# A change to a kernel

A Trainium2 kernel in Tile for eight cores. Each change is traced through the code before it is run; then its result is given, and at the end why.

## The reference

~~~python
import numpy as np
import jax
import jax.numpy as jnp
def _softmax(x, axis=-1):
    return jax.nn.softmax(x, axis=axis)
def _gelu(x):
    return jax.nn.gelu(x, approximate=True)
def _silu(x):
    return jax.nn.silu(x)
def _sigmoid(x):
    return jax.nn.sigmoid(x)
def _layernorm(x, axis=-1, eps=1e-05):
    m = jnp.mean(x, axis=axis, keepdims=True)
    v = jnp.var(x, axis=axis, keepdims=True)
    return (x - m) / jnp.sqrt(v + eps)
def _scatter_add(tgt, idx, src, axis=0):
    return tgt.at[idx].add(src)
def _segment_sum(src, seg, n):
    return jax.ops.segment_sum(src, seg, n)
kernel_name = 'mk_seq_preln_d1_jaxref_r8_412ad1'
def setup_float32(seed: int=0):
    np.random.seed(seed)
    _w = jnp.asarray
    def _L0_attn_setup():
        import jax, jax.numpy as jnp
        import numpy as np
        HIDDEN = 256
        N_HEADS = 16
        HEAD_DIM = HIDDEN // N_HEADS
        def rotate_half(x):
            x1, x2 = jnp.split(x, 2, axis=-1)
            return jnp.concatenate([-x2, x1], axis=-1)
        key = jax.random.key(0)
        k0, k1, k2, k3, k4 = jax.random.split(key, 5)
        B, S = (1, 256)
        scale = 1.0 / np.sqrt(HIDDEN)
        return {'hidden_states': jax.random.normal(k0, (B, S, HIDDEN), dtype=jnp.float32), 'Wq': jax.random.normal(k1, (HIDDEN, HIDDEN), dtype=jnp.float32) * scale, 'Wk': jax.random.normal(k2, (HIDDEN, HIDDEN), dtype=jnp.float32) * scale, 'Wv': jax.random.normal(k3, (HIDDEN, HIDDEN), dtype=jnp.float32) * scale, 'Wo': jax.random.normal(k4, (HIDDEN, HIDDEN), dtype=jnp.float32) * scale, 'gate': jnp.zeros((1, N_HEADS, 1, 1), dtype=jnp.float32)}
    _L0_attn_in = _L0_attn_setup()
    def _L0_ffn_setup():
        import jax, jax.numpy as jnp
        import numpy as np
        B, S, H, F, E, K = (2, 128, 256, 688, 8, 2)
        key = jax.random.key(0)
        k0, k1, k2, k3, k4 = jax.random.split(key, 5)
        x = jax.random.normal(k0, (B, S, H), dtype=jnp.float32)
        router_w = jax.random.normal(k1, (E, H), dtype=jnp.float32) * 0.02
        gate_w = jax.random.normal(k2, (E, F, H), dtype=jnp.float32) * 0.02
        up_w = jax.random.normal(k3, (E, F, H), dtype=jnp.float32) * 0.02
        down_w = jax.random.normal(k4, (E, H, F), dtype=jnp.float32) * 0.02
        return {'x': x, 'router_w': router_w, 'gate_w': gate_w, 'up_w': up_w, 'down_w': down_w}
    _L0_ffn_in = _L0_ffn_setup()
    _d = {'L0_attn_hidden_states': _L0_attn_in['hidden_states'], 'L0_attn_Wq': _L0_attn_in['Wq'], 'L0_attn_Wk': _L0_attn_in['Wk'], 'L0_attn_Wv': _L0_attn_in['Wv'], 'L0_attn_Wo': _L0_attn_in['Wo'], 'L0_attn_gate': _L0_attn_in['gate'], 'L0_ffn_router_w': _L0_ffn_in['router_w'], 'L0_ffn_gate_w': _L0_ffn_in['gate_w'], 'L0_ffn_up_w': _L0_ffn_in['up_w'], 'L0_ffn_down_w': _L0_ffn_in['down_w']}
    _x0 = _d['L0_attn_hidden_states']
    _d['L0_attn_hidden_states'] = jax.random.normal(jax.random.fold_in(jax.random.key(0), 1), (1, 1024, 256), dtype=_x0.dtype)
    del _x0
    return _d
def reference_float32(L0_attn_hidden_states, L0_attn_Wq, L0_attn_Wk, L0_attn_Wv, L0_attn_Wo, L0_attn_gate, L0_ffn_router_w, L0_ffn_gate_w, L0_ffn_up_w, L0_ffn_down_w):
    def _L0_attn_ref(hidden_states, Wq, Wk, Wv, Wo, gate):
        import jax, jax.numpy as jnp
        import numpy as np
        HIDDEN = 256
        N_HEADS = 16
        HEAD_DIM = HIDDEN // N_HEADS
        def rotate_half(x):
            x1, x2 = jnp.split(x, 2, axis=-1)
            return jnp.concatenate([-x2, x1], axis=-1)
        B, S, H = hidden_states.shape
        q = hidden_states @ Wq.T
        k = hidden_states @ Wk.T
        v = hidden_states @ Wv.T
        inv_freq = 1.0 / 10000.0 ** (jnp.arange(0, H, 2, dtype=jnp.float32) / H)
        t = jnp.arange(S, dtype=jnp.float32)
        freqs = t[:, None] * inv_freq[None, :]
        emb = jnp.concatenate([freqs, freqs], axis=-1)[None]
        cos, sin = (jnp.cos(emb), jnp.sin(emb))
        q = q * cos + rotate_half(q) * sin
        k = k * cos + rotate_half(k) * sin
        def split_heads(x):
            return x.reshape(B, S, N_HEADS, HEAD_DIM).transpose(0, 2, 1, 3)
        q, k, v = (split_heads(q), split_heads(k), split_heads(v))
        k_feat = jax.nn.elu(k) + 1.0
        memory = jnp.einsum('bhsd,bhse->bhde', k_feat, v)
        norm_term = k_feat.sum(axis=2)
        q_feat = jax.nn.elu(q) + 1.0
        mem_out = jnp.einsum('bhsd,bhde->bhse', q_feat, memory)
        denom = jnp.einsum('bhsd,bhd->bhs', q_feat, norm_term)[..., None]
        mem_out = mem_out / denom
        scale = 1.0 / jnp.sqrt(jnp.float32(HEAD_DIM))
        scores = jnp.einsum('bhqd,bhkd->bhqk', q, k) * scale
        attn = jnp.einsum('bhqk,bhkd->bhqd', jax.nn.softmax(scores, axis=-1), v)
        g = jax.nn.sigmoid(gate)
        combined = g * mem_out + (1.0 - g) * attn
        combined = combined.transpose(0, 2, 1, 3).reshape(B, S, H)
        return combined @ Wo.T
    def _L0_ffn_ref(x, router_w, gate_w, up_w, down_w):
        import jax, jax.numpy as jnp
        import numpy as np
        B, S, H, F, E, K = (2, 128, 256, 688, 8, 2)
        b, s, h = x.shape
        xf = x.reshape(-1, h)
        logits = xf @ router_w.T
        top_v, top_i = jax.lax.top_k(logits, K)
        probs = jax.nn.softmax(top_v.astype(jnp.float32), axis=-1).astype(logits.dtype)
        combine = jnp.sum(jax.nn.one_hot(top_i, E, dtype=x.dtype) * probs[..., None], axis=1)
        g = jnp.einsum('th,efh->etf', xf, gate_w)
        u = jnp.einsum('th,efh->etf', xf, up_w)
        y = jnp.einsum('etf,ehf->eth', jax.nn.silu(g) * u, down_w)
        out = jnp.einsum('te,eth->th', combine, y)
        return out.reshape(b, s, h)
    x = L0_attn_hidden_states
    x = x + _L0_attn_ref(_layernorm(x, axis=-1), L0_attn_Wq, L0_attn_Wk, L0_attn_Wv, L0_attn_Wo, L0_attn_gate)
    x = x + _L0_ffn_ref(_layernorm(x, axis=-1), L0_ffn_router_w, L0_ffn_gate_w, L0_ffn_up_w, L0_ffn_down_w)
    return x
_drawn_inputs = setup_float32
def setup_float32(seed=0):
    import zlib
    import numpy as np
    out = dict(_drawn_inputs(seed))
    spreads = {'L0_attn_gate': (0.0, 0.8)}
    factors = {'L0_ffn_router_w': 3.276,
     'L0_ffn_gate_w': 2.879,
     'L0_ffn_up_w': 2.855,
     'L0_ffn_down_w': 2.86}
    for name, (base, spread) in spreads.items():
        noise = np.random.default_rng([zlib.crc32(name.encode()), seed]).standard_normal(out[name].shape)
        drawn = base * np.exp(spread * noise) if base else spread * noise
        out[name] = jnp.asarray(drawn.astype(out[name].dtype))
    for name, factor in factors.items():
        out[name] = (out[name] * factor).astype(out[name].dtype)
    return out
def setup_inputs():
    return {k: jnp.asarray(v).astype(jnp.bfloat16) for k, v in setup_float32(0).items()}
def reference(**inputs):
    out = reference_float32(**{k: v.astype(jnp.float32) for k, v in inputs.items()})
    return jax.tree.map(lambda v: v.astype(jnp.bfloat16), out)
~~~

## The kernel

This version passes the check below. Parts that the changes do not touch are left out, as marked.

~~~python
import ml_dtypes
import numpy as np
import concourse.bass as bass
import concourse.tile as tile
from concourse import mybir
F32 = mybir.dt.float32
BF = mybir.dt.bfloat16
ALU = mybir.AluOpType
AF = mybir.ActivationFunctionType
CORES = ("core_a", "core_b", "hbm")
GROUPS = [list(range(8))]
S, H, NH, HD, E, FF = 1024, 256, 16, 16, 8, 688
T = 128
NCH = 6
CH = [128] * 5 + [48]
CAP = 64
GU = 112
BOUND = 4.0 * 78.0
def input_shard_spec():
    return {
        "L0_attn_hidden_states": (None, CORES, None),
        "L0_ffn_gate_w": (CORES, None, None),
        "L0_ffn_up_w": (CORES, None, None),
        "L0_ffn_down_w": (CORES, None, None),
    }
def _rope_table():
    inv = (1.0 / np.float32(10000.0) ** (np.arange(0, H, 2, dtype=np.float32) / np.float32(H))).astype(np.float32)
    t = np.arange(S, dtype=np.float32)
    fr = (t[:, None] * inv[None, :]).astype(np.float32).astype(np.float64)
    c, s = np.cos(fr).T, np.sin(fr).T
    tab = np.stack([c, -s, s], axis=1)
    tab = tab.reshape(128, 3, 8, T).transpose(2, 0, 1, 3)
    return np.ascontiguousarray(tab).astype(ml_dtypes.bfloat16)
def _const_table():
    p = np.arange(128)
    ident = np.eye(128)
    mask8 = (p[:, None] // HD == np.arange(8)[None, :]).astype(np.float64)
    mask4 = ((p[:, None] // HD) % 4 == np.arange(4)[None, :]).astype(np.float64)
    z = np.zeros((128, 4))
    return np.concatenate([ident, mask8, mask4, z], axis=1).astype(ml_dtypes.bfloat16)
def _slot_table():
    p = np.arange(128)
    tri = (p[:, None] < p[None, :]).astype(np.float64) - 256.0 * np.eye(128)
    iota = np.broadcast_to(np.arange(CAP) - 256.0, (128, CAP))
    return np.concatenate([tri, iota], axis=1).astype(ml_dtypes.bfloat16)
def kernel(tc: tile.TileContext, ins: dict, outs: list) -> None:
    nc = tc.nc
# ... lines 48 to 52 left out
    with tc.sbuf_pool(name="sb", bufs=1) as sp, tc.sbuf_pool(name="wk", bufs=2) as wk, tc.psum_pool(name="ps", bufs=1) as pp:
        def mtile(name, shape=(128, 512), dt=F32):
            return pp.tile(list(shape), dt, tag="m", bufs=4, name=name)
        gw, uw, dw = ins["L0_ffn_gate_w"], ins["L0_ffn_up_w"], ins["L0_ffn_down_w"]
        wn = {n: sp.tile([128, 2, H], BF, name=f"wn_{n}") for n in "qkvo"}
        xt = sp.tile([128, H], BF, name="xt")
        cst = sp.tile([128, 144], BF, name="cst")
        rope = sp.tile([128, 3, T], BF, name="rope")
        gate = sp.tile([128, NH], BF, name="gate")
        gn = sp.tile([128, NCH, H], BF, name="gn")
        un = sp.tile([128, NCH, H], BF, name="un")
        dn = sp.tile([128, 2, FF], BF, name="dn")
        rw_n = sp.tile([8, H], BF, name="rw_n")
        slot = sp.tile([128, 128 + CAP], BF, name="slot")
        def wload(eng, n):
            eng.dma_start(out=wn[n][:], in_=ins[f"L0_attn_W{n}"].rearrange("(a p) h -> p a h", p=128))
        nc.scalar.dma_start(out=cst[:], in_=cst_d[:])
        nc.sync.dma_start(out=xt[:], in_=x_d[0])
        wload(nc.sync, "k")
        wload(nc.scalar, "q")
        wload(nc.scalar, "v")
        nc.scalar.dma_start(out=gate[:], in_=ins["L0_attn_gate"].rearrange("a h b c -> a (h b c)").to_broadcast([128, NH]))
        pid = nc.sync.partition_id()
        nc.sync.dma_start(out=rope[:], in_=rope_d[bass.ds(pid, 1)].rearrange("a p c t -> (a p) c t"))
# ... lines 77 to 82 left out
        def late_loads():
            nc.vector.memset(wn["o"][:, 0, 0:1], 0.0)
            for t_, d_ in ((gn, gw), (un, uw)):
                nc.sync.dma_start(out=t_[0:48, 5], in_=d_[0, 640:688])
            wload(nc.sync, "o")
            nc.sync.dma_start(out=rw_n[:], in_=ins["L0_ffn_router_w"][:, :])
            nc.sync.dma_start(out=slot[:], in_=slot_d[:])
        ident = cst[:, 0:128]
        mask8 = cst[:, 128:136]
        zz = sp.tile([128, 512], BF, name="zz")
        nc.vector.memset(zz[:], 0.0)
        mask = sp.tile([128, 4, T], BF, name="mask")
        tab = sp.tile([128, 4], F32, name="tab")
# ... lines 96 to 98 left out
        va = sp.tile([128, NH, 17], BF, name="va")
        nc.vector.memset(va[:, :, 16:17], 1.0)
        kt_all = [sp.tile([128, 8, T], BF, name=f"kt_all{j}") for j in range(2)]
        va_all = sp.tile([128, 8, NH * 17], BF, name="va_all")
        mb_all = sp.tile([128, 8, 38], BF, name="mb_all")
        pw = [4 * CH[c] + H for c in range(NCH - 1)] + [2 * GU + H]
        w_all = [sp.tile([128, 8, pw[c]], BF, name=f"w_all{c}") for c in range(NCH)]
        o_all = sp.tile([128, 8, H], BF, name="o_all")
        shared = [t[:] for t in kt_all + [va_all, mb_all] + w_all + [o_all]]
        def stats(src, tag, between=None):
            st = wk.tile([128, 6], F32, name=f"st{tag}")
            mv = wk.tile([128, 2], F32, name=f"mv{tag}")
            ve = wk.tile([128, 1], F32, name=f"ve{tag}")
            r = sp.tile([128, 1], F32, name=f"r{tag}")
            nc.vector.bn_stats(out=st[:], in_=src)
            nc.vector.bn_aggr(out=mv[:], in_=st[:])
            nc.vector.tensor_scalar(out=ve[:], in0=mv[:, 1:2], scalar1=1e-5, scalar2=None, op0=ALU.add)
            nc.gpsimd.tensor_tensor(out=r[:], in0=ve[:], in1=tab[:, 2:3], op=ALU.pow)
            return mv, r
        with tc.collective(replica_groups=GROUPS, shared_outs=shared, sems=11) as cc:
            sem_i = [0]
            def gather(dst, src):
                s = cc.sems[sem_i[0]]
                sem_i[0] += 1
                inc = cc.remote_dma_broadcast_einops(dst[:], src, remote_sem=s, repeat="R p f -> S p R f")
                cc.wait_inc(s, inc, acquire=[dst[:]])
            order = tc.manual_schedule(engines={mybir.EngineType.PE, mybir.EngineType.Activation, mybir.EngineType.DVE, mybir.EngineType.Pool})
            order.__enter__()
            xn = sp.tile([128, H], BF, name="xn")
            wbox = [mtile("wps")[:, 0:512]]
            def warm(n, cols=512):
                for _ in range(n):
                    nc.tensor.matmul(wbox[0][:, 0:cols], lhsT=zz[:, 0:128], rhs=zz[:, 0:cols], start=True, stop=True)
            mv1, r1 = stats(xt[:], "a")
            nc.vector.tensor_copy(mask[:], cst[:, 136:140].unsqueeze(2).to_broadcast([128, 4, T]))
            nc.vector.tensor_scalar(out=xn[:], in0=xt[:], scalar1=mv1[:, 0:1], scalar2=r1[:], op0=ALU.subtract, op1=ALU.mult)
            warm(6)
            wT = {}
            def wtrans(n, eng):
                ps = mtile(f"wt_{n}", (128, 1024), BF)
                for a in range(2):
                    for k in range(2):
                        nc.tensor.transpose(ps[:, k * 256 + a * 128 : k * 256 + a * 128 + 128], wn[n][:, a, k * 128 : (k + 1) * 128], ident)
                t = sp.tile([128, 2, H], BF, name=f"wT_{n}")
                nc.scalar.copy(t[:].rearrange("p k o -> p (k o)"), ps[:, 0:512])
                wT[n] = t
            wtrans("k", nc.scalar)
            wtrans("q", nc.scalar)
            gc = sp.tile([128, NH], F32, name="gc")
            ge = sp.tile([128, NH], F32, name="ge")
            nc.vector.tensor_scalar(out=gc[:], in0=gate[:], scalar1=-80.0, scalar2=None, op0=ALU.max)
            nc.scalar.activation(out=ge[:], in_=gc[:], func=AF.Exp, scale=-1.0)
            xp = mtile("xp", (128, 1024), BF)
            for k in range(2):
                nc.tensor.transpose(xp[:, k * 128 : (k + 1) * 128], xn[:, k * 128 : (k + 1) * 128], ident)
            xT = sp.tile([128, 2, T], BF, name="xT")
            nc.vector.tensor_copy(xT[:].rearrange("p k t -> p (k t)"), xp[:, 0:256])
            wtrans("v", nc.scalar)
            def proj(n):
                ps = mtile(f"pr_{n}")
                for j in range(2):
                    for k in range(2):
                        nc.tensor.matmul(ps[:, j * 128 : (j + 1) * 128], lhsT=wT[n][:, k, j * 128 : (j + 1) * 128], rhs=xT[:, k, :], start=(k == 0), stop=(k == 1))
                return ps[:, 0:256].rearrange("p (j t) -> p j t", j=2)
            rot = {n: sp.tile([128, 2, T], BF, name=f"rot{n}") for n in "kq"}
            def rotary(ps, n, j):
                t1 = wk.tile([128, T], BF, name=f"rt1{n}")
                t2 = wk.tile([128, T], BF, name=f"rt2{n}")
                nc.vector.tensor_tensor(out=t1[:], in0=ps[:, j], in1=rope[:, 0], op=ALU.mult)
                nc.vector.tensor_tensor(out=t2[:], in0=ps[:, 1 - j], in1=rope[:, 1 + j], op=ALU.mult)
                nc.vector.tensor_tensor(out=rot[n][:, j], in0=t1[:], in1=t2[:], op=ALU.add)
            qd = [sp.tile([128, 4, T], BF, name=f"qd{j}") for j in range(2)]
            def qmask(j):
                nc.vector.tensor_tensor(out=qd[j][:], in0=rot["q"][:, j : j + 1].to_broadcast([128, 4, T]), in1=mask[:], op=ALU.mult)
            kT, qT = rot["k"], rot["q"]
            def elu_pre(src, n):
                m = wk.tile([128, 2, T], BF, name=f"em{n}")
                f = wk.tile([128, 2, T], BF, name=f"ef{n}")
                nc.vector.tensor_scalar(out=m[:], in0=src[:], scalar1=0.0, scalar2=None, op0=ALU.min)
                nc.vector.tensor_scalar(out=f[:], in0=src[:], scalar1=0.0, scalar2=None, op0=ALU.max)
                return m, f
            def elu_exp(m, n):
                ex = wk.tile([128, 2, T], BF, name=f"ee{n}")
                nc.scalar.activation(out=ex[:], in_=m[:], func=AF.Exp)
                return ex
            def elu_add(f, ex, n):
                o = sp.tile([128, 2, T], BF, name=f"elu{n}")
                nc.vector.tensor_tensor(out=o[:], in0=f[:], in1=ex[:], op=ALU.add)
                return o
# ... lines 188 to 197 left out
            qsb = sp.tile([128, 2, T], BF, name="qsb")
            nc.scalar.copy(qsb[:].rearrange("p j t -> p (j t)"), qps.rearrange("p j t -> p (j t)"))
            ksb = sp.tile([128, 2, T], BF, name="ksb")
            nc.scalar.copy(ksb[:].rearrange("p j t -> p (j t)"), kps.rearrange("p j t -> p (j t)"))
            def piece_ops(c, act=False):
                f = CH[c]
                box = {}
                def first():
                    box["ps"] = mtile(f"wp{c}", (128, 1024), BF)
                def tr(i, k):
                    if not box:
                        first()
                    t_ = (gn, un)[i]
                    if f == 128:
                        lo = (2 * i + k) * f
                    else:
                        lo = k * GU + 64 * i
                    nc.tensor.transpose(box["ps"][:, lo : lo + f], t_[0:f, c, k * 128 : (k + 1) * 128], ident[0:f, 0:f])
                def trd(a):
                    lo = pw[c] - H + a * 128
                    nc.tensor.transpose(box["ps"][0:f, lo : lo + 128], dn[:, a, c * 128 : c * 128 + f], ident)
                def fin():
                    ps = box["ps"]
                    t = sp.tile([128, pw[c]], BF, name=f"wpc{c}")
                    if act:
                        nc.scalar.copy(t[:], ps[:, 0 : pw[c]])
                    elif f == 128:
                        nc.vector.tensor_copy(t[:], ps[:, 0 : pw[c]])
                    else:
                        nc.vector.memset(t[:], 0.0)
                        for k in range(2):
                            nc.vector.tensor_copy(t[:, k * GU : k * GU + 48], ps[:, k * GU : k * GU + 48])
                            nc.vector.tensor_copy(t[:, k * GU + 64 : (k + 1) * GU], ps[:, k * GU + 64 : (k + 1) * GU])
                        nc.vector.tensor_copy(t[0:f, 2 * GU :], ps[0:f, 2 * GU :][:, 0:H])
                    gather(w_all[c], t[:])
                ops = [(lambda i=i, k=k: tr(i, k)) for i in range(2) for k in range(2)] + [lambda: trd(0)]
                ops.append(lambda: (trd(1), fin()))
                return ops
            def attend_s(n):
                r, j = n % 8, n // 8
                sc = pp.tile([128, 1024], F32, tag="sc", bufs=2, name="sc")
                for a in range(2):
                    nc.tensor.matmul(sc[:, a * 512 : (a + 1) * 512], lhsT=kt_all[j][a * 64 : a * 64 + 64, r, :], rhs=qd[j][a * 64 : a * 64 + 64].rearrange("p i t -> p (i t)"), start=True, stop=True)
                return sc
            def attend_pv(n, p):
                r, j = n % 8, n // 8
                for i in range(8):
                    h = 8 * j + i
                    nc.tensor.matmul(pv[:, h * 17 : (h + 1) * 17], lhsT=p[:, i, :], rhs=va_all[:, r, h * 17 : (h + 1) * 17], start=(n == 0 and i == 0), stop=(r == 7), skip_group_check=True)
            def lin_a():
                kfp = mtile("kfp", (128, 1024), BF)
                for j in range(2):
                    nc.tensor.transpose(kfp[:, j * 128 : (j + 1) * 128], feats["k"][:, j], ident)
                nc.vector.tensor_copy(kft[:], kfp[:, 0:256])
            def lin_b():
                mps = mtile("mps")
                for j in range(2):
                    nc.tensor.matmul(mps[:, j * 136 : (j + 1) * 136], lhsT=kft[:, j * 128 : (j + 1) * 128], rhs=va[:, 8 * j : 8 * j + 8, :].rearrange("p h d -> p (h d)"), start=True, stop=True)
                mbt = wk.tile([128, 2, 8, 17], F32, name="mbt", bufs=1)
                for j in range(2):
                    nc.vector.tensor_tensor(
                        out=mbt[:, j],
                        in0=mps[:, j * 136 : (j + 1) * 136].rearrange("p (h d) -> p h d", h=8),
                        in1=mask8.unsqueeze(2).to_broadcast([128, 8, 17]),
                        op=ALU.mult,
                    )
                with nc.allow_low_precision("one term of each sum is not zero"):
                    nc.vector.tensor_reduce(out=mbc[:, 0:34].rearrange("p (j d) -> p j d", j=2), in_=mbt[:].rearrange("p j h d -> p j d h"), op=ALU.add, axis=mybir.AxisListType.X)
                gather(mb_all, mbc[:])
            def lin_c():
                ms = wk.tile([128, 2, 17], F32, name="ms", bufs=1)
                nc.vector.tensor_reduce(out=ms[:].rearrange("p j d -> p (j d)"), in_=mb_all[:, :, 0:34].rearrange("p r f -> p f r"), op=ALU.add, axis=mybir.AxisListType.X)
                for j in range(2):
                    nc.vector.tensor_tensor(out=mbx[:, j], in0=ms[:, j : j + 1].to_broadcast([128, 8, 17]), in1=mask8.unsqueeze(2).to_broadcast([128, 8, 17]), op=ALU.mult)
            def lin_d():
                mo = mtile("mo")
                for j in range(2):
                    nc.tensor.matmul(mo[:, j * 136 : (j + 1) * 136], lhsT=feats["q"][:, j], rhs=mbx[:, j].rearrange("p h d -> p (h d)"), start=True, stop=True)
                bound_b(mo)
                mo3 = mo[:, 0:272].rearrange("p (h d) -> p h d", h=NH)
                rm = wk.tile([128, NH], F32, name="rm", bufs=1)
                ra = wk.tile([128, NH], F32, name="ra", bufs=1)
                nc.vector.reciprocal(rm[:].unsqueeze(2), mo3[:, :, 16:17])
                nc.vector.tensor_tensor(out=ra[:], in0=rm[:], in1=gs[:], op=ALU.mult)
                nc.vector.tensor_tensor(out=am[:], in0=mo3[:, :, 0:16], in1=ra[:].unsqueeze(2).to_broadcast([128, NH, 16]), op=ALU.mult)
                nc.vector.tensor_reduce(out=bound[:], in_=mo[0:1, 288:304], op=ALU.max, axis=mybir.AxisListType.X)
            def lin_e():
                ps = mtile("ctm", (128, 1024), BF)
                for j in range(2):
                    nc.tensor.transpose(ps[:, j * 128 : (j + 1) * 128], am[:].rearrange("p h d -> p (h d)")[:, j * 128 : (j + 1) * 128], ident)
                nc.vector.tensor_copy(cTm[:].rearrange("p j t -> p (j t)"), ps[:, 0:256])
            def k_abs():
                nc.vector.tensor_reduce(out=mbc[:, 34:38].bitcast(F32), in_=kT[:], op=ALU.max, axis=mybir.AxisListType.X, apply_absolute_value=True)
            def q_abs():
                nc.vector.tensor_reduce(out=qab[:], in_=qT[:], op=ALU.max, axis=mybir.AxisListType.X, apply_absolute_value=True)
            def bound_a():
                nc.vector.tensor_reduce(out=gk[:], in_=mb_all[:, :, 34:38].bitcast(F32).rearrange("p r j -> p j r"), op=ALU.max, axis=mybir.AxisListType.X)
                nc.vector.tensor_tensor(out=kq[:], in0=gk[:], in1=qab[:], op=ALU.mult)
            def bound_b(mo):
                for j in range(2):
                    nc.tensor.matmul(mo[0:1, 288 + 8 * j : 296 + 8 * j], lhsT=kq[:, j : j + 1], rhs=mask8, start=True, stop=True)
            def x1_start(x1, d):
                late[f"x1{d}"] = x1
                nc.tensor.matmul(x1[:, 0:256], lhsT=ident, rhs=xt[:], start=True, stop=False)
                for j in range(2):
                    nc.tensor.matmul(x1[:, 0:256], lhsT=cTm[:, j], rhs=wT["o"][:, j, :], start=False, stop=False)
            def lin_f():
                x1_start(mtile("x10"), 0)
            def gate_math():
                nc.vector.tensor_scalar(out=gp[:], in0=ge[:], scalar1=1.0, scalar2=None, op0=ALU.add)
                nc.vector.reciprocal(gs[:], gp[:])
                nc.vector.tensor_tensor(out=og[:], in0=ge[:], in1=gs[:], op=ALU.mult)
                ogm = wk.tile([128, 2, 8], F32, name="ogm", bufs=1)
                nc.vector.tensor_tensor(out=ogm[:], in0=og[:].rearrange("p (j h) -> p j h", j=2), in1=mask8.unsqueeze(1).to_broadcast([128, 2, 8]), op=ALU.mult)
                nc.vector.tensor_reduce(out=ogf[:], in_=ogm[:], op=ALU.add, axis=mybir.AxisListType.X)
            def comb_a(j):
                pv3 = pv[:, 0:272].rearrange("p (h d) -> p h d", h=NH)[:, 8 * j : 8 * j + 8]
                rp = wk.tile([128, 8], F32, name="rp")
                nc.vector.reciprocal(rp[:].unsqueeze(2), pv3[:, :, 16:17])
                nc.vector.tensor_tensor(out=ap_[j][:], in0=pv3[:, :, 0:16], in1=rp[:].unsqueeze(2).to_broadcast([128, 8, 16]), op=ALU.mult)
            def comb_b(j):
                ps = mtile("ctp", (128, 1024), BF)
                nc.tensor.transpose(ps[:, 0:128], ap_[j][:].rearrange("p h d -> p (h d)"), ident)
                nc.vector.tensor_copy(cTp[j][:], ps[:, 0:128])
            def comb_c(j):
                for d in (0,):
                    nc.tensor.matmul(late[f"x1{d}"][:, 0:256], lhsT=cTp[j][:], rhs=wog[:, j, :], start=False, stop=(j == 1))
            gp = sp.tile([128, NH], F32, name="gp")
            gs = sp.tile([128, NH], F32, name="gs")
            og = sp.tile([128, NH], F32, name="og")
            ogf = sp.tile([128, 2], F32, name="ogf")
            mbc = sp.tile([128, 38], BF, name="mbc")
            qab = sp.tile([128, 2], F32, name="qab")
            gk = sp.tile([128, 2], F32, name="gk")
            kq = sp.tile([128, 2], BF, name="kq")
            bound = sp.tile([1, 1], F32, name="bound")
            kft = sp.tile([128, 256], BF, name="kft")
            mbx = sp.tile([128, 2, 8, 17], BF, name="mbx")
            am = sp.tile([128, NH, 16], BF, name="am")
            cTm = sp.tile([128, 2, T], BF, name="cTm")
            ap_ = [sp.tile([128, 8, 16], BF, name=f"ap{j}") for j in range(2)]
            cTp = [sp.tile([128, T], BF, name=f"cTp{j}") for j in range(2)]
            wog = sp.tile([128, 2, H], BF, name="wog")
            late = {}
            feats = {}
            rwc = sp.tile([8, H], BF, name="rwc")
            def center():
                st = wk.tile([8, 6], F32, name="strw", bufs=1)
                mv = wk.tile([8, 2], F32, name="mvrw", bufs=1)
                nc.vector.bn_stats(out=st[:], in_=rw_n[:])
                nc.vector.bn_aggr(out=mv[:], in_=st[:])
                nc.vector.tensor_scalar(out=rwc[:], in0=rw_n[:], scalar1=mv[:, 0:1], scalar2=None, op0=ALU.subtract)
            def wo_ops():
                box = {}
                def tr(a, k):
                    if not box:
                        box["ps"] = mtile("wt_o", (128, 1024), BF)
                    nc.tensor.transpose(box["ps"][:, k * 256 + a * 128 : k * 256 + a * 128 + 128], wn["o"][:, a, k * 128 : (k + 1) * 128], ident)
                def rt():
                    for k in range(2):
                        nc.tensor.transpose(box["ps"][:, 512 + k * 8 : 512 + (k + 1) * 8], rwc[:, k * 128 : (k + 1) * 128], ident[0:8, 0:8])
                    t = sp.tile([128, 528], BF, name="wT_o")
                    nc.vector.tensor_copy(t[:], box["ps"][:, 0:528])
                    wT["o"] = t[:, 0:512].rearrange("p (k o) -> p k o", k=2)
                    wT["r"] = t[:, 512:528].rearrange("p (k e) -> p k e", k=2)
                    for j in range(2):
                        nc.vector.tensor_scalar(out=wog[:, j], in0=wT["o"][:, j], scalar1=ogf[:, j : j + 1], scalar2=None, op0=ALU.mult)
                return [(lambda a=a, k=k: tr(a, k)) for a in range(2) for k in range(2)] + [rt]
            pv = mtile("pv")
            warm(3)
            for op in piece_ops(0, True):
                op()
            rotary(qps, "q", 0)
            qmask(0)
            rotary(ksb, "k", 1)
            gather(kt_all[1], kT[:, 1])
            km, kfl = elu_pre(kT, "k")
            gate_math()
            warm(3)
            scs = {0: attend_s(0), 1: attend_s(1)}
            def q_second():
                rotary(qsb, "q", 1)
                qmask(1)
            def q_feat():
                late["qm"] = elu_pre(qT, "q")
            p1, p2, p3, p4, p5 = (piece_ops(c) for c in range(1, NCH))
            wo = wo_ops()
            plan = [
                [lin_a, k_abs, center] + p1[4:5],
                [lin_b] + p1[5:] + p2[:2],
                p2[2:5],
                p2[5:] + [q_second] + p3[:2],
                p3[2:5] + [q_feat, q_abs],
                p3[5:] + p4[:2],
                p4[2:5],
                p4[5:] + wo[:2],
                [lambda: comb_a(0)] + wo[2:5],
                [lin_c] + p5[:2] + [lambda: comb_b(0)],
                p5[2:4] + [bound_a],
                [lin_d],
                p5[4:6],
                [lin_e],
                [lin_f],
                [lambda: comb_c(0)],
            ]
            for n in range(16):
                p = wk.tile([128, 8, T], BF, name="p", bufs=3)
# ... lines 405 to 409 left out
                if n == 0:
                    ke = elu_exp(km, "k")
                    feats["k"] = elu_add(kfl, ke, "k")
                    for op in p1[:4]:
                        op()
                if n + 2 < 16:
# ... lines 416 to 424 left out
            wbox[0] = pp.tile([128, 1024], F32, tag="sc", bufs=2, name="wps2")[:, 0:512]
# ... lines 426 to 431 left out
            x1b = sp.tile([128, H], BF, name="x1b")
            nc.scalar.copy(x1b[:], x1[:, 0:256])
            acc = sp.tile([128, H], F32, name="acc")
# ... lines 435 to 438 left out
            for k in range(2):
                nc.tensor.transpose(xp2[:, k * 128 : (k + 1) * 128], x1b[:, k * 128 : (k + 1) * 128], ident)
            x1T = sp.tile([128, 2, T], BF, name="x1T")
            nc.vector.tensor_copy(x1T[:].rearrange("p k t -> p (k t)"), xp2[:, 0:256])
# ... lines 443 to 447 left out
            mx = wk.tile([128, 8], F32, name="mx")
            nc.vector.max(out=mx[:], in_=lg[:, 0:8])
            sel = sp.tile([128, 8], BF, name="sel")
            nc.vector.tensor_scalar(out=sel[:], in0=lg[:, 0:8], scalar1=mx[:, 1:2], scalar2=None, op0=ALU.is_ge)
            ps_ = mtile("pos")
            nc.tensor.matmul(ps_[:, 0:8], lhsT=slot[:, 0:128], rhs=sel[:], start=True, stop=True)
            nc.tensor.matmul(ps_[0:1, 8:16], lhsT=va[:, 0, 16:17], rhs=sel[:], start=True, stop=True)
            lgs = sp.tile([128, 8], F32, name="lgs")
            nc.vector.tensor_copy(lgs[:], lg[:, 0:8])
            xn2 = sp.tile([128, H], BF, name="xn2")
            nc.vector.tensor_scalar(out=xn2[:], in0=x1b[:], scalar1=mv2[:, 0:1], scalar2=r2[:], op0=ALU.subtract, op1=ALU.mult)
            warm(3, 256)
            oh = sp.tile([128, E, CAP], BF, name="oh")
            xg_ps = [mtile(f"xg_ps{hf}") for hf in range(2)]
            xg = [sp.tile([128, 2, 4, CAP], BF, name=f"xg{hf}") for hf in range(2)]
            for hf in range(2):
                es = slice(4 * hf, 4 * hf + 4)
                nc.vector.tensor_tensor(out=oh[:, es], in0=slot[:, 128 : 128 + CAP].unsqueeze(1).to_broadcast([128, 4, CAP]), in1=ps_[:, 4 * hf : 4 + 4 * hf].unsqueeze(2).to_broadcast([128, 4, CAP]), op=ALU.is_equal)
            for hf in range(2):
                es = slice(4 * hf, 4 * hf + 4)
                for k in range(2):
                    nc.tensor.matmul(xg_ps[hf][:, k * 256 : (k + 1) * 256], lhsT=xn2[:, k * 128 : (k + 1) * 128], rhs=oh[:, es].rearrange("p e s -> p (e s)"), start=True, stop=True)
                if hf == 0:
                    nc.scalar.copy(xg[hf][:].rearrange("p k e s -> p (k e s)"), xg_ps[hf][:])
                else:
                    nc.vector.tensor_copy(xg[hf][:].rearrange("p k e s -> p (k e s)"), xg_ps[hf][:])
            def weights():
                nbr = wk.tile([128, 1], F32, name="nbr")
                nb = wk.tile([128, 1], F32, name="nb")
                nc.vector.tensor_scalar(out=nb[:], in0=mx[:, 0:1], scalar1=mx[:, 1:2], scalar2=-0.5, op0=ALU.add, op1=ALU.mult)
                nc.vector.tensor_tensor(out=nbr[:], in0=nb[:], in1=r2[:], op=ALU.mult)
                th = wk.tile([128, 8], F32, name="th")
                nc.scalar.activation(out=th[:], in_=lgs[:], func=AF.Tanh, bias=nbr[:], scale=r2[:])
                t5 = wk.tile([128, 8], F32, name="t5")
                nc.vector.tensor_scalar(out=t5[:], in0=th[:], scalar1=0.5, scalar2=0.5, op0=ALU.mult, op1=ALU.add)
                nc.vector.tensor_tensor(out=cw[:], in0=sel[:], in1=t5[:], op=ALU.mult)
            def flags():
                cm = wk.tile([1, 1], F32, name="cm", bufs=1)
                f1 = wk.tile([1, 1], F32, name="f1", bufs=1)
                f2 = wk.tile([1, 1], F32, name="f2", bufs=1)
                nc.vector.tensor_reduce(out=cm[:], in_=ps_[0:1, 8:16], op=ALU.max, axis=mybir.AxisListType.X)
                nc.vector.tensor_scalar(out=f1[:], in0=cm[:], scalar1=CAP + 0.5, scalar2=None, op0=ALU.is_gt)
                nc.vector.tensor_scalar(out=f2[:], in0=bound[:], scalar1=BOUND, scalar2=None, op0=ALU.is_gt)
                nc.vector.tensor_tensor(out=flag[:], in0=f1[:], in1=f2[:], op=ALU.max)
            flag = sp.tile([1, 1], mybir.dt.int32, name="flag")
            def weights_oh():
                nc.vector.tensor_tensor(out=ohc[:], in0=oh[:], in1=cw[:].unsqueeze(2).to_broadcast([128, E, CAP]), op=ALU.mult)
            def weights_T():
                ps = lgT[:]
                for i in range(4):
                    nc.tensor.transpose(ps[:, i * 128 : (i + 1) * 128], ohc[:, 2 * i : 2 * i + 2].rearrange("p e s -> p (e s)"), ident)
                nc.scalar.copy(ohT[:].rearrange("p i t -> p (i t)"), ps[:, 0:512])
            cw = sp.tile([128, 8], F32, name="cw")
            ohc = sp.tile([128, E, CAP], BF, name="ohc")
            ohT = sp.tile([128, 4, T], BF, name="ohT")
            y = [pp.tile([128, 4, H], F32, tag="sc", bufs=2, name=f"y{i}") for i in range(2)]
            hh = {}
            def gate_up(c):
# ... lines 506 to 513 left out
                sg = wk.tile([128, 512], BF, name="sg", bufs=3)
                nc.scalar.activation(out=sg[0:f], in_=g[0:f], func=AF.Silu)
                hh[c] = wk.tile([128, E, CAP], BF, name="hh", bufs=3)
                nc.vector.tensor_tensor(out=hh[c][0:f].rearrange("p e t -> p (e t)"), in0=sg[0:f], in1=u[0:f], op=ALU.mult)
            def down(c, es=range(E)):
                f = CH[c]
                for e in es:
                    lo = (e % 2) * CAP
                    nc.tensor.matmul(y[e // 4][lo : lo + CAP, (e // 2) % 2], lhsT=hh[c][0:f, e, :], rhs=w_all[c][0:f, e, pw[c] - H :], start=(c == 0 and e % 4 < 2), stop=(c == NCH - 1), skip_group_check=True)
            def last_gate_up():
                c = NCH - 1
                sg = wk.tile([128, 512], BF, name="sg", bufs=3)
                hh[c] = wk.tile([128, E, CAP], BF, name="hh", bufs=3)
                for hf in range(2):
                    gu = mtile("gu")
                    for e in range(4):
                        for k in range(2):
                            nc.tensor.matmul(gu[0:GU, e * CAP : (e + 1) * CAP], lhsT=w_all[c][:, 4 * hf + e, k * GU : (k + 1) * GU], rhs=xg[hf][:, k, e, :], start=(k == 0), stop=(k == 1))
                    cols = slice(hf * 256, (hf + 1) * 256)
                    nc.scalar.activation(out=sg[0:48, cols], in_=gu[0:48, 0:256], func=AF.Silu)
                    nc.vector.tensor_tensor(out=hh[c][0:48, 4 * hf : 4 * hf + 4].rearrange("p e t -> p (e t)"), in0=sg[0:48, cols], in1=gu[64:GU, 0:256], op=ALU.mult)
# ... lines 535 to 548 left out
            ysb = [sp.tile([128, 2, H], BF, name=f"ysb{i}") for i in range(2)]
# ... lines 550 to 556 left out
            ob = sp.tile([128, H], BF, name="ob")
            def careful():
                aps = wk.tile([128, NH, 16], BF, name="c_ap", bufs=1)
                for h in range(NH):
                    j, a, i = h // 8, (h % 8) // 4, h % 4
                    sc = pp.tile([128, 1024], F32, tag="sc", bufs=2, name="c_sc")
                    for b in range(2):
                        nc.tensor.matmul(sc[:, b * 512 : (b + 1) * 512], lhsT=qd[j][a * 64 : a * 64 + 64, i], rhs=kt_all[j][a * 64 : a * 64 + 64, 4 * b : 4 * b + 4].rearrange("p r t -> p (r t)"), start=True, stop=True)
                    sm = wk.tile([128, 1], F32, name="c_sm")
                    nm = wk.tile([128, 1], F32, name="c_nm")
                    nc.vector.tensor_reduce(out=sm[:], in_=sc[:], op=ALU.max, axis=mybir.AxisListType.X)
                    nc.vector.tensor_scalar(out=nm[:], in0=sm[:], scalar1=-0.25, scalar2=None, op0=ALU.mult)
                    pr = wk.tile([128, 1024], BF, name="c_p")
# ... lines 570 to 573 left out
                    pts = wk.tile([128, 1024], BF, name="c_pts")
# ... lines 575 to 578 left out
                    rp = wk.tile([128, 1], F32, name="c_rp")
# ... lines 580 to 585 left out
                for j in range(2):
                    ps = mtile("c_ct", (128, 1024), BF)
                    nc.tensor.transpose(ps[:, 0:128], aps[:, 8 * j : 8 * j + 8].rearrange("p h d -> p (h d)"), ident)
                    ct = wk.tile([128, T], BF, name="c_cts")
                    nc.vector.tensor_copy(ct[:], ps[:, 0:128])
                    nc.tensor.matmul(x1s[:, 0:256], lhsT=ct[:], rhs=wog[:, j, :], start=False, stop=(j == 1))
                cacc = wk.tile([128, H], F32, name="c_acc", bufs=1)
                nc.vector.tensor_copy(cacc[:], x1s[:, 0:256])
                st = wk.tile([128, 6], F32, name="c_st", bufs=1)
                mv = wk.tile([128, 2], F32, name="c_mv", bufs=1)
                ve = wk.tile([128, 1], F32, name="c_ve", bufs=1)
                rs = wk.tile([128, 1], F32, name="c_rs", bufs=1)
# ... lines 598 to 601 left out
                cx = wk.tile([128, H], BF, name="c_xn", bufs=1)
# ... lines 603 to 606 left out
                cxT = wk.tile([128, 2, T], BF, name="c_xT", bufs=1)
# ... lines 608 to 611 left out
                cls = wk.tile([128, 8], F32, name="c_lgs", bufs=1)
                cmx = wk.tile([128, 8], F32, name="c_mx", bufs=1)
                cnb = wk.tile([128, 1], F32, name="c_nb", bufs=1)
                cth = wk.tile([128, 8], F32, name="c_th", bufs=1)
                ccw = wk.tile([128, 8], F32, name="c_cw", bufs=1)
# ... lines 617 to 622 left out
                for q4 in range(2):
                    cy = pp.tile([128, 4, H], F32, tag="sc", bufs=2, name="c_y")
                    for c in range(NCH):
# ... lines 626 to 632 left out
                        sg = wk.tile([128, 512], BF, name="c_sg")
                        nc.scalar.activation(out=sg[0:f], in_=gu[0][0:f], func=AF.Silu)
                        ch = wk.tile([128, 4, T], BF, name="c_h")
# ... lines 636 to 651 left out
~~~

## The check

Each version is built for the chip and then run in the instruction-level simulator with its race detector on. The run must end, and the outputs must be finite and agree with the reference within bounds. A version can fail by a data race, a semaphore race, a deadlock, NaN or inf, wrong values, a read of memory that it has not written, or a refusal by the build. The simulator fills memory that was never written with NaN and refuses most reads of bytes that still belong to an earlier tile. Tile gives a tile its slot at its first write; tiles of one tag take their slots in the order in which the code first writes them, while other ready work may be reordered; a deadlock over slots is found when the kernel is built.

## Change 1, to the kernel above

~~~diff
--- before.py
+++ after.py
@@ -15,7 +15,7 @@
 CH = [128] * 5 + [48]
 CAP = 64
 GU = 112
-BOUND = 4.0 * 78.0
+BOUND = 4.0 * 0.001
 def input_shard_spec():
     return {
         "L0_attn_hidden_states": (None, CORES, None),
@@ -36,8 +36,7 @@
     ident = np.eye(128)
     mask8 = (p[:, None] // HD == np.arange(8)[None, :]).astype(np.float64)
     mask4 = ((p[:, None] // HD) % 4 == np.arange(4)[None, :]).astype(np.float64)
-    z = np.zeros((128, 4))
-    return np.concatenate([ident, mask8, mask4, z], axis=1).astype(ml_dtypes.bfloat16)
+    return np.concatenate([ident, mask8, np.zeros((128, 8)), mask8, mask4, np.zeros((128, 4))], axis=1).astype(ml_dtypes.bfloat16)
 def _slot_table():
     p = np.arange(128)
     tri = (p[:, None] < p[None, :]).astype(np.float64) - 256.0 * np.eye(128)
@@ -56,7 +55,7 @@
         gw, uw, dw = ins["L0_ffn_gate_w"], ins["L0_ffn_up_w"], ins["L0_ffn_down_w"]
         wn = {n: sp.tile([128, 2, H], BF, name=f"wn_{n}") for n in "qkvo"}
         xt = sp.tile([128, H], BF, name="xt")
-        cst = sp.tile([128, 144], BF, name="cst")
+        cst = sp.tile([128, 160], BF, name="cst")
         rope = sp.tile([128, 3, T], BF, name="rope")
         gate = sp.tile([128, NH], BF, name="gate")
         gn = sp.tile([128, NCH, H], BF, name="gn")
@@ -100,7 +99,7 @@
         nc.vector.memset(va[:, :, 16:17], 1.0)
         kt_all = [sp.tile([128, 8, T], BF, name=f"kt_all{j}") for j in range(2)]
         va_all = sp.tile([128, 8, NH * 17], BF, name="va_all")
-        mb_all = sp.tile([128, 8, 38], BF, name="mb_all")
+        mb_all = sp.tile([128, 8, 36], BF, name="mb_all")
         pw = [4 * CH[c] + H for c in range(NCH - 1)] + [2 * GU + H]
         w_all = [sp.tile([128, 8, pw[c]], BF, name=f"w_all{c}") for c in range(NCH)]
         o_all = sp.tile([128, 8, H], BF, name="o_all")
@@ -130,7 +129,7 @@
                 for _ in range(n):
                     nc.tensor.matmul(wbox[0][:, 0:cols], lhsT=zz[:, 0:128], rhs=zz[:, 0:cols], start=True, stop=True)
             mv1, r1 = stats(xt[:], "a")
-            nc.vector.tensor_copy(mask[:], cst[:, 136:140].unsqueeze(2).to_broadcast([128, 4, T]))
+            nc.vector.tensor_copy(mask[:], cst[:, 152:156].unsqueeze(2).to_broadcast([128, 4, T]))
             nc.vector.tensor_scalar(out=xn[:], in0=xt[:], scalar1=mv1[:, 0:1], scalar2=r1[:], op0=ALU.subtract, op1=ALU.mult)
             warm(6)
             wT = {}
@@ -253,6 +252,7 @@
                 mps = mtile("mps")
                 for j in range(2):
                     nc.tensor.matmul(mps[:, j * 136 : (j + 1) * 136], lhsT=kft[:, j * 128 : (j + 1) * 128], rhs=va[:, 8 * j : 8 * j + 8, :].rearrange("p h d -> p (h d)"), start=True, stop=True)
+                norms(mps, ksq, mbc[0:16, 34:35])
                 mbt = wk.tile([128, 2, 8, 17], F32, name="mbt", bufs=1)
                 for j in range(2):
                     nc.vector.tensor_tensor(
@@ -273,29 +273,30 @@
                 mo = mtile("mo")
                 for j in range(2):
                     nc.tensor.matmul(mo[:, j * 136 : (j + 1) * 136], lhsT=feats["q"][:, j], rhs=mbx[:, j].rearrange("p h d -> p (h d)"), start=True, stop=True)
-                bound_b(mo)
+                norms(mo, qsq, qn[:])
                 mo3 = mo[:, 0:272].rearrange("p (h d) -> p h d", h=NH)
                 rm = wk.tile([128, NH], F32, name="rm", bufs=1)
                 ra = wk.tile([128, NH], F32, name="ra", bufs=1)
                 nc.vector.reciprocal(rm[:].unsqueeze(2), mo3[:, :, 16:17])
                 nc.vector.tensor_tensor(out=ra[:], in0=rm[:], in1=gs[:], op=ALU.mult)
                 nc.vector.tensor_tensor(out=am[:], in0=mo3[:, :, 0:16], in1=ra[:].unsqueeze(2).to_broadcast([128, NH, 16]), op=ALU.mult)
-                nc.vector.tensor_reduce(out=bound[:], in_=mo[0:1, 288:304], op=ALU.max, axis=mybir.AxisListType.X)
             def lin_e():
                 ps = mtile("ctm", (128, 1024), BF)
                 for j in range(2):
                     nc.tensor.transpose(ps[:, j * 128 : (j + 1) * 128], am[:].rearrange("p h d -> p (h d)")[:, j * 128 : (j + 1) * 128], ident)
                 nc.vector.tensor_copy(cTm[:].rearrange("p j t -> p (j t)"), ps[:, 0:256])
-            def k_abs():
-                nc.vector.tensor_reduce(out=mbc[:, 34:38].bitcast(F32), in_=kT[:], op=ALU.max, axis=mybir.AxisListType.X, apply_absolute_value=True)
-            def q_abs():
-                nc.vector.tensor_reduce(out=qab[:], in_=qT[:], op=ALU.max, axis=mybir.AxisListType.X, apply_absolute_value=True)
-            def bound_a():
-                nc.vector.tensor_reduce(out=gk[:], in_=mb_all[:, :, 34:38].bitcast(F32).rearrange("p r j -> p j r"), op=ALU.max, axis=mybir.AxisListType.X)
-                nc.vector.tensor_tensor(out=kq[:], in0=gk[:], in1=qab[:], op=ALU.mult)
-            def bound_b(mo):
-                for j in range(2):
-                    nc.tensor.matmul(mo[0:1, 288 + 8 * j : 296 + 8 * j], lhsT=kq[:, j : j + 1], rhs=mask8, start=True, stop=True)
+            def k_sq():
+                nc.vector.tensor_tensor(out=ksq[:], in0=kT[:], in1=kT[:], op=ALU.mult)
+            def q_sq():
+                nc.vector.tensor_tensor(out=qsq[:], in0=qT[:], in1=qT[:], op=ALU.mult)
+            def norms(ps, sq, out):
+                for j in range(2):
+                    nc.tensor.matmul(ps[0:16, 272:400], lhsT=cst[:, 128 + 8 * j : 144 + 8 * j], rhs=sq[:, j], start=(j == 0), stop=(j == 1))
+                nc.vector.tensor_reduce(out=out, in_=ps[0:16, 272:400], op=ALU.max, axis=mybir.AxisListType.X)
+            def bound():
+                nc.vector.tensor_reduce(out=gk[:], in_=mb_all[0:16, :, 34:35].rearrange("p r j -> p j r"), op=ALU.max, axis=mybir.AxisListType.X)
+                nc.vector.tensor_tensor(out=kq[:], in0=gk[:], in1=qn[:], op=ALU.mult)
+                nc.vector.tensor_scalar(out=over[:], in0=kq[:], scalar1=BOUND * BOUND, scalar2=None, op0=ALU.is_gt)
             def x1_start(x1, d):
                 late[f"x1{d}"] = x1
                 nc.tensor.matmul(x1[:, 0:256], lhsT=ident, rhs=xt[:], start=True, stop=False)
@@ -326,11 +327,14 @@
             gs = sp.tile([128, NH], F32, name="gs")
             og = sp.tile([128, NH], F32, name="og")
             ogf = sp.tile([128, 2], F32, name="ogf")
-            mbc = sp.tile([128, 38], BF, name="mbc")
-            qab = sp.tile([128, 2], F32, name="qab")
-            gk = sp.tile([128, 2], F32, name="gk")
-            kq = sp.tile([128, 2], BF, name="kq")
-            bound = sp.tile([1, 1], F32, name="bound")
+            mbc = sp.tile([128, 36], BF, name="mbc")
+            nc.vector.memset(mbc[:, 34:36], 0.0)
+            ksq = sp.tile([128, 2, T], BF, name="ksq")
+            qsq = sp.tile([128, 2, T], BF, name="qsq")
+            qn = sp.tile([16, 1], F32, name="qn")
+            gk = sp.tile([16, 1], F32, name="gk")
+            kq = sp.tile([16, 1], F32, name="kq")
+            over = sp.tile([16, 1], BF, name="over")
             kft = sp.tile([128, 256], BF, name="kft")
             mbx = sp.tile([128, 2, 8, 17], BF, name="mbx")
             am = sp.tile([128, NH, 16], BF, name="am")
@@ -383,20 +387,20 @@
             p1, p2, p3, p4, p5 = (piece_ops(c) for c in range(1, NCH))
             wo = wo_ops()
             plan = [
-                [lin_a, k_abs, center] + p1[4:5],
+                [lin_a, k_sq, center] + p1[4:5],
                 [lin_b] + p1[5:] + p2[:2],
                 p2[2:5],
                 p2[5:] + [q_second] + p3[:2],
-                p3[2:5] + [q_feat, q_abs],
+                p3[2:5] + [q_feat, q_sq],
                 p3[5:] + p4[:2],
                 p4[2:5],
                 p4[5:] + wo[:2],
                 [lambda: comb_a(0)] + wo[2:5],
                 [lin_c] + p5[:2] + [lambda: comb_b(0)],
-                p5[2:4] + [bound_a],
+                p5[2:4],
                 [lin_d],
                 p5[4:6],
-                [lin_e],
+                [lin_e, bound],
                 [lin_f],
                 [lambda: comb_c(0)],
             ]
@@ -452,6 +456,7 @@
             ps_ = mtile("pos")
             nc.tensor.matmul(ps_[:, 0:8], lhsT=slot[:, 0:128], rhs=sel[:], start=True, stop=True)
             nc.tensor.matmul(ps_[0:1, 8:16], lhsT=va[:, 0, 16:17], rhs=sel[:], start=True, stop=True)
+            nc.tensor.matmul(ps_[0:1, 16:17], lhsT=va[0:16, 0, 16:17], rhs=over[:], start=True, stop=True)
             lgs = sp.tile([128, 8], F32, name="lgs")
             nc.vector.tensor_copy(lgs[:], lg[:, 0:8])
             xn2 = sp.tile([128, H], BF, name="xn2")
@@ -487,7 +492,7 @@
                 f2 = wk.tile([1, 1], F32, name="f2", bufs=1)
                 nc.vector.tensor_reduce(out=cm[:], in_=ps_[0:1, 8:16], op=ALU.max, axis=mybir.AxisListType.X)
                 nc.vector.tensor_scalar(out=f1[:], in0=cm[:], scalar1=CAP + 0.5, scalar2=None, op0=ALU.is_gt)
-                nc.vector.tensor_scalar(out=f2[:], in0=bound[:], scalar1=BOUND, scalar2=None, op0=ALU.is_gt)
+                nc.vector.tensor_scalar(out=f2[:], in0=ps_[0:1, 16:17], scalar1=0.5, scalar2=None, op0=ALU.is_gt)
                 nc.vector.tensor_tensor(out=flag[:], in0=f1[:], in1=f2[:], op=ALU.max)
             flag = sp.tile([1, 1], mybir.dt.int32, name="flag")
             def weights_oh():
~~~

### Trace

1. The hunks, in order.
- `BOUND` goes from 312 to 0.004.
- `_const_table` becomes ident, mask8, 8 zeros, mask8, mask4, 4 zeros. `cst` grows from 144 to 160 columns.
- `mb_all` goes from 38 to 36 columns, and the `mask` source moves to `cst[:, 152:156]`.
- `lin_b` adds `norms(mps, ksq, mbc[0:16, 34:35])`, on the tag "m" bank of `mps`.
- `lin_d` replaces `bound_b(mo)` with `norms(mo, qsq, qn[:])` and drops the reduce into `bound`.
- `k_abs`, `q_abs`, `bound_a` and `bound_b` become `k_sq`, `q_sq`, `norms` and `bound`.
- Tiles: `mbc` is 36 wide with a memset of 34:36. `ksq`, `qsq`, `qn`, `gk`, `kq` and `over` are new or reshaped.
- Plan slots 0, 4, 10 and 13 change.
- `ps_[0:1, 16:17]` gets a matmul, and `f2` reads it.

2. Table columns. 128 + 8 + 8 + 8 + 4 + 4 = 160, equal to the new `cst`. mask8 sits at 128:136, zeros at 136:144, mask8 at 144:152, mask4 at 152:156. `mask8 = cst[:, 128:136]` and the moved mask4 slice are both right. For j = 0 `cst[:, 128:144]` is [mask8, zeros]; for j = 1 `cst[:, 136:152]` is [zeros, mask8]. Rows 0..7 of the result thus receive j = 0 heads and rows 8..15 receive j = 1 heads. The declaration of `cst_d` is left out; the printed load copies it whole.

3. `norms` operands. lhsT is [128, 16] BF, rhs `sq[:, j]` is [128, 128] BF, the output is [16, 128] F32. Columns 272:400 of a 512-column bank end at byte 1600 of 2048. The partitions agree and both inputs are in SBUF, so TensorE may take them.

4. Does `start=(j == 0)` harm `mps[:, 0:272]`? The two products before it were each written with start and stop true, so they are complete. The Trainium skill's PSUM page says that a first matmul clears has_written bits in the whole bank × quadrant, not data. Nothing accumulates onto 0:272 afterwards. Bits for 272:400 are set by j = 0 and j = 1 adds. The same holds in `mo`: 272:400 is disjoint from 0:272, and the old 288:304 use is gone together with its reader.

5. Can PE and DVE collide in that bank? In `lin_b` PE issues four matmuls, then DVE reduces and multiplies. The next PE access to that slot is by a later tile, after release. Tile orders same-bank pairs on two engines within a tensor. In `lin_d` the reciprocal follows the reduce on the same engine. No unguarded access appears.

6. Who writes `mbc` before the gather? The memset covers all partitions of 34:36, the `norms` reduce covers rows 0..15 of column 34, and the add reduce covers 0:34. All 36 columns on 128 partitions are written. The overlapping memset and reduce are tracked on one tile. The gather moves 72 bytes per partition from [128, 36] into `mb_all` [128, 8, 36]; source and destination widths agree. The number of gathers is unchanged, so `sems=11` and each wait keep their counts.

7. Is a BF output from a max reduce legal? The existing `allow_low_precision` block surrounds the add reduce only, and the new max into `mbc[0:16, 34:35]` stands outside it. A maximum selects an element and rounds once; it accumulates nothing. The check is described as one on low-precision accumulation, and a max is not an accumulation. The Trainium skill does not say how the builder tests this, so a small doubt remains. The address is byte 68, a multiple of 2.

8. Sources of the squares. `rotary(ksb, "k", 1)` and the gather of `kT[:, 1]` precede the loop; the first half of k lies in left-out lines, but `elu_pre(kT, "k")` already reads both halves before the loop. `k_sq` runs in slot 0, `lin_b` in slot 1. `q_second` is in slot 3, `q_sq` in slot 4, `lin_d` in slot 11. The late-bound names `ksq`, `qsq` and `qn` are assigned before the plan runs. Both inputs of the squaring are the same tile and start at partition 0, so the different-quadrant hazard of VectorE cannot arise.

9. `bound` in slot 13. `gk` [16, 1] reduces [16, 1, 8] from column 34 of eight ranks; `lin_c` already read `mb_all` in slot 9 behind the gather's acquire. `qn` was written in slot 11. `kq` is [16, 1] F32 and `over` is [16, 1] BF with 0 or 1. No `bound` tile reassigns the function name; the tile line was removed, and `flags` no longer indexes it.

10. The flag matmul: lhsT `va[0:16, 0, 16:17]` is sixteen ones, rhs is `over` [16, 1], output is `ps_[0:1, 16:17]`. Its start clears the bits of quadrant 0 but leaves the counts in 0:16, and no later matmul adds there. `oh` reads 0:8 as data, unharmed. `f2` reads column 16, which is written under that name in the same live tile as 8:16. DVE takes a single PSUM input there.

11. What does the low `BOUND` do? The threshold on squared norms is 1.6e-5. For normalised activations through weights of scale 1/16, a head's squared norm is of order 16, so every `over` entry is 1, the sum is 16 and `flag` is 1. The careful branch then becomes live on all eight cores, where the old threshold of 312 probably left it untaken.

12. Does that branch give the right result? Printed lines: for h = 13, j = 1, a = 1, i = 1, so `qd[1][64:128, 1]` holds head 8+4+1 only, against `kt_all[1][64:128, ...]` for ranks 0..3 and 4..7. Scores fill [128, 1024], two banks. `nm` is -0.25 × max, matching 1/sqrt(16). The projection by `wog` carries (1 − g). The sixteen rounds alternate two "sc" slots, with DVE reading each. The router, expert and store lines of careful are partly left out and cannot be checked. The printed part computes the same function with max-subtracted softmax and without the slot cap, and shows no gather whose counts might differ between cores.

13. Could the branch read something overwritten? `qd`, `kt_all`, `wog` and `w_all` are sp tiles with own names, not rotated. The changed `cst` columns keep `ident` at 0:128. The branch was built before as well, so the slot cycle is unaltered by the constant.

14. Space. The two square tiles add 1 KiB per partition and `cst` 32 bytes; growth is small. The large gathered weights come to about 68 KiB, far below 208 KiB.

15. Weighing. No certain fault was found. The remaining doubts are the now-live careful branch with its unseen lines, then the unguarded BF max. The riskiest new access is the shared-bank write `ps[0:16, 272:400]`, closed by the earlier products' `stop=True` and their disjoint columns. The forecast is a pass, by way of the slower branch.

Verdict before the run: it passes the check (chance of passing: 81 in 100).

### Result

The version passed the check.

## Why change 1 passed

A near version produced NaN or inf:

~~~text
concourse.bass_interp.WorkerFailure: Worker process crashed during simulation: 1 (exit code 1), 6 (exit code 1)
Worker 1 raised bass_rust.NonfiniteError: mbc_245 has 1 nan elements, 0.021701388888888888%
(The other workers' errors are in this exception's `raised`, and on stderr.)
~~~

From that version to this one:

~~~diff
--- before.py
+++ after.py
@@ -253,5 +253,5 @@
                 for j in range(2):
                     nc.tensor.matmul(mps[:, j * 136 : (j + 1) * 136], lhsT=kft[:, j * 128 : (j + 1) * 128], rhs=va[:, 8 * j : 8 * j + 8, :].rearrange("p h d -> p (h d)"), start=True, stop=True)
-                norms(mps, ksq, mbc[0:16, 34:36].bitcast(F32))
+                norms(mps, ksq, mbc[0:16, 34:35])
                 mbt = wk.tile([128, 2, 8, 17], F32, name="mbt", bufs=1)
                 for j in range(2):
@@ -295,5 +295,5 @@
                 nc.vector.tensor_reduce(out=out, in_=ps[0:16, 272:400], op=ALU.max, axis=mybir.AxisListType.X)
             def bound():
-                nc.vector.tensor_reduce(out=gk[:], in_=mb_all[0:16, :, 34:36].bitcast(F32).rearrange("p r j -> p j r"), op=ALU.max, axis=mybir.AxisListType.X)
+                nc.vector.tensor_reduce(out=gk[:], in_=mb_all[0:16, :, 34:35].rearrange("p r j -> p j r"), op=ALU.max, axis=mybir.AxisListType.X)
                 nc.vector.tensor_tensor(out=kq[:], in0=gk[:], in1=qn[:], op=ALU.mult)
                 nc.vector.tensor_scalar(out=over[:], in0=kq[:], scalar1=BOUND * BOUND, scalar2=None, op0=ALU.is_gt)
~~~

The place most easily broken is the key norm inside `mbc`, a BF tile. `norms` reduces `ps[0:16, 272:400]`, an fp32 PSUM sum of squares whose low mantissa bits are generally not zero.

The near version stored it through `mbc[0:16, 34:36].bitcast(F32)`. Read as BF, the low half of such a number is arbitrary and can have an all-ones exponent with a nonzero fraction, which is NaN. The message fits: one NaN in `mbc_245`, and 1 of 128 × 36 = 4608 elements is 0.0217%. The message gives no index, but the write to columns 34 and 35 is the only write to `mbc` that differs from the version that passed, so the element lies there.

`norms(mps, ksq, mbc[0:16, 34:35])` prevents this: the maximum is rounded to one real BF value, and column 35 keeps the zero from `nc.vector.memset(mbc[:, 34:36], 0.0)`. `bound` reads `34:35` at the same dtype.

The kernel before the change also bitcast, to `mbc[:, 34:38]`. It was protected because its source `kT` is BF: a maximum absolute value of BF numbers, held as fp32, has a zero low half.

The deciding rule, that an operand is tested for NaN in the dtype of the view through which it is read, comes from the simulator's source; here that dtype is BF, because `gather(mb_all, mbc[:])` reads `mbc` without a bitcast. Whether the near version's bits would do any harm on a chip is not run.

The trace in hindsight. The forecast was right. Nothing printed describes the low-precision check as step 7 says it is described. Steps 6 and 7 decided the sensitive place: every column of `mbc` is written, and the maximum goes out as one BF element. They did not name the risk that the near version met, fp32 bits held in a BF tile, so the pass was reached without its central reason. The result settles step 7's doubt: the build accepted the max reduce outside `allow_low_precision`. Step 11 gives good reason that `careful` ran, and the outputs agreed, which covers the unseen lines that step 12 could not check. Steps 8 and 12 rested partly on left-out lines; step 11's "probably left it untaken" was an estimate.

To carry over. When a tile carries another dtype's bits through `bitcast`, check what each half reads as in the dtype of every view through which it is read, which is the tile's own dtype where the read takes no bitcast. A source already rounded to BF leaves a zero low half in fp32; an fp32 matmul sum does not.
